# A change to a kernel

A Trainium2 kernel in raw Bass. Each change is traced through the code before it is run; then its result is given, and at the end why.

## The inputs

The reference program's inputs, by name, type and shape:

~~~text
L0_attn_x: float32 [4, 1024, 512]
L0_attn_norm1_w: float32 [512]
L0_attn_wq: float32 [512, 256]
L0_attn_wk: float32 [512, 256]
L0_attn_wv: float32 [512, 512]
L0_attn_w_ig: float32 [512, 8]
L0_attn_b_ig: float32 [8]
L0_attn_w_fg: float32 [512, 8]
L0_attn_b_fg: float32 [8]
L0_attn_w_og: float32 [512, 512]
L0_attn_mh_w: float32 [512]
L0_attn_w_out: float32 [512, 512]
L0_attn_norm2_w: float32 [512]
L0_attn_w_gate: float32 [512, 2048]
L0_attn_w_up: float32 [512, 2048]
L0_attn_w_down: float32 [2048, 512]
L0_ffn_lut: float32 [16]
L0_ffn_gate_idx: int32 [1376, 512]
L0_ffn_up_idx: int32 [1376, 512]
L0_ffn_down_idx: int32 [512, 1376]
~~~

## The kernel

This version passes the check below. Parts that the changes do not touch are left out, as marked.

~~~python
import concourse.bass as bass
from concourse import mybir
from contextlib import ExitStack
import numpy as np
P = 128
D = 512
KT = D // P
H = 8
DQ = 32
DV = 64
VS = DV + 1
G = 2
HG = H // G
BATCH, SEQ = 4, 1024
TOK = 512
NB = TOK // P
HALVES = SEQ // TOK
# ... lines 18 to 20 left out
NM = FF // P
# ... lines 22 to 24 left out
UNITS = NB * G
# ... lines 26 to 39 left out
def plan(kind):
    first, end = span_of(kind)
# ... lines 42 to 76 left out
RW = 72
QSCALE = float(DQ) ** -0.5
class Steps:
    def __init__(self, sem, per_pass, names, credit=0, ahead=0):
        self.sem, self.per_pass, self.names, self.credit, self.ahead = sem, per_pass, names, credit, ahead
# ... lines 82 to 84 left out
        b, half = at
# ... lines 86 to 93 left out
    def __init__(self, sem, per_pass, names, early, credit=0):
# ... lines 95 to 107 left out
        self.down = Steps(sems["pe_down"], per_pass, ["done"], credit=2 + done)
        self.tanh = Steps(sems["act_tanh"], per_pass, ["done"], credit=done)
        self.hid = Steps(sems["act_hid"], per_pass, ["hi"], credit=done)
# ... lines 111 to 113 left out
def program(nc, x, w_attn, w_gates, norm1, b_gates, mh_w, norm2, w_mlp, lut, idx, out):
# ... lines 115 to 117 left out
    with ctx:
        def sb(name, shape, dt=f32):
            return ctx.enter_context(nc.sbuf_tensor(name, shape, dt))
        def sem(name):
            return ctx.enter_context(nc.semaphore(name))
        mlp_parts = nc.dram_tensor("mlp_parts", (NM, P, 6 * D), f32, kind="Internal").ap()
        ghost_parts = nc.dram_tensor("ghost_parts", (NFP, P, 6 * D), f32, kind="Internal").ap()
# ... lines 125 to 127 left out
        mlp_rows = nc.dram_tensor("mlp_rows", (BATCH * SEQ, D), f32, kind="Internal").ap()
        WQ = [sb(f"qk_w_{s}", [P, KT, D], f32r) for s in ("hi", "lo")]
        with nc.sbuf_tensor("look_w", [P, 16, D], f32) as look_w:
# ... lines 131 to 133 left out
        WVO = [sb(f"vo_w_{s}", [P, 2, KT, D], f32r) for s in ("hi", "lo")]
        WO = [sb(f"out_w_{s}", [P, KT, D], f32r) for s in ("hi", "lo")]
# ... lines 136 to 140 left out
        W3 = sb("gud", [P, 2, 3, 2, D], f32r)
        XN = [sb(f"xn_{i}", [P, NB, D]) for i in range(2)]
        XH = [[sb(f"act{i}_{s}", [P, KT, TOK], f32r) for s in ("hi", "lo")] for i in range(2)]
        th = sb("th", [P, TOK])
        hm = sb("hm", [P, TOK])
        HH = [sb(f"hidden_{s}", [P, TOK], f32r) for s in ("hi", "lo")]
        qkT = sb("qkT", [P, 2, G, TOK])
        kn = sb("kn", [P, NB, H * DQ])
        va = sb("va", [P, NB * H * VS + P - VS])
        qbd = sb("qbd", [P, HG, P])
        ar = sb("ar", [P, HG, P])
        ex = sb("ex", [P, HG, P])
        ct = sb("ct", [P, HG, P])
        vw = sb("vw", [P, 2, HG, VS])
        tt = sb("tt", [P, HG, VS])
# ... lines 156 to 161 stand in the diff
        mx = sb("mx", [H, 1 + TOK])
        gcar = sb("gcar", [H, 1])
        rn = sb("rn", [P, NB * RW + G * NB])
        gn = sb("gn", [P, NB, 2 * H])
# ... lines 166 to 170 left out
        mv = sb("mv", [P, NB, 2])
        ve = sb("ve", [P, NB])
        rs = sb("rs", [P, NB])
# ... lines 174 to 179 left out
        bdm = sb("bdm", [P, HG])
# ... lines 181 to 211 left out
        ACC = [ctx.enter_context(nc.psum_tensor(f"acc{i}", [P, D], f32)) for i in range(NB)]
        GB = ctx.enter_context(nc.psum_tensor("gate_bank", [P, TOK], f32))
        UB = ctx.enter_context(nc.psum_tensor("up_bank", [P, TOK], f32))
        A = ctx.enter_context(nc.psum_tensor("bank_a", [P, TOK], f32))
        B = ctx.enter_context(nc.psum_tensor("bank_b", [P, TOK], f32))
        AB = [B, A]
# ... lines 218 to 222 left out
        mlp_lo = [sem(f"mlp_lo_{s}") for s in ("gu", "dn")]
        st_gu = [sem(f"st_gu{i}") for i in range(2)]
        st_dn = [sem(f"st_dn{i}") for i in range(2)]
        vec_copy = sem("vec_copy")
        ld_xt = [sem(f"ld_xt{i}") for i in range(2)]
        st_xt = sem("st_xt")
# ... lines 229 to 234 stand in the diff
        ld_wv = [sem(f"ld_wv{i}") for i in range(2)]
        ld_vo = [sem(f"ld_vo{i}") for i in range(2)]
        st_vo = sem("st_vo")
        ld_idx = [sem(f"ld_idx{i}") for i in range(2)]
# ... lines 239 to 243 left out
        st_x1 = sem("st_x1")
        st_mlp = [sem(f"st_mlp{i}") for i in range(2)]
        st_out = [sem(f"st_out{i}") for i in range(2)]
        pool_const = sem("pool_const")
        vec_const = sem("vec_const")
# ... lines 249 to 254 left out
        sp_passed = sem("sp_passed")
# ... lines 256 to 261 left out
        pe_unit = FirstAhead(sem("pe_unit"), UNITS, ["exponents", "scores", "values", "state"], 2, credit=1)
# ... lines 263 to 272 left out
        act_hoT = Steps(sem("act_hoT"), NB, ["hi"])
        act_h2T = Steps(sem("act_h2T"), NB, ["hi"])
        act_xT = Steps(sem("act_xT"), NB, ["hi"], ahead=NB)
# ... lines 276 to 279 left out
        vec_unit = FirstAhead(sem("vec_unit"), UNITS, ["masked", "weights", "before", "heads", "update", "state"], 1)
        vec_norm = Steps(sem("vec_norm"), NB, ["size", "floor", "inverse", "divided", "squares", "sums", "mean", "scaled", "gated"])
        vec_hoT = Steps(sem("vec_hoT"), NB, ["lo"])
        vec_x1 = Steps(sem("vec_x1"), NB, ["x1", "stats", "mv", "ms", "ms2"])
# ... lines 284 to 291 stand in the diff
        pool_mx = Steps(sem("pool_mx"), NB, ["done"], credit=1)
        act_qbd = Steps(sem("act_qbd"), UNITS, ["h0", "h1", "h2", "h3"])
        pool_vw = Steps(sem("pool_vw"), UNITS, ["done"])
        pool_norm = Steps(sem("pool_norm"), NB, ["root"])
        pool_x1 = Steps(sem("pool_x1"), NB, ["root"])
        pool_ln = Steps(sem("pool_ln"), 1, ["root", "root1"], ahead=1)
        vec_rest = Steps(sem("vec_rest"), 2 * NB, ["done"], credit=1 - BATCH * HALVES * 2 * NB)
# ... lines 299 to 308 left out
        MLP = Tiles(tile_sems, NM, 0)
        GHO = Tiles(tile_sems, NF, BATCH * HALVES * (NM - NF))
        POOL_CONSTS = 14
        IDENT_DONE = 3
        FIRST, SECOND, TAIL = (0, 0), (0, 1), (BATCH, 0)
        def here(at, place):
            return isinstance(at[0], int) and at == place
        def previous(at):
            return at[0], at[1] - 1
# ... lines 318 to 334 left out
        pair = look_w[:, 4:6, :]
# ... lines 336 to 360 left out
        def pick(at, u, even, odd):
            return odd if here(at, FIRST) and u % 2 else even
# ... lines 363 to 370 left out
        def loads(of, at, t):
            b, half = at
            if of is MLP:
                return b * (NM * 16) + ((half * NM + t) // 2 + 1) * 16
            done = BATCH * HALVES * (NM - NF) // 2
            return b * (NF * 16) + (done + (half * NF + t) // 2 + 1) * 16
        def slot(of, at, t):
            return (at[1] * (NM if of is MLP else NF) + t) % 2
        PRE = (0, -1)
        def tiles_left(e, steps, at):
            if not here(at, FIRST):
                e.wait_ge(steps.sem, steps.before(previous(at)))
        def wait(e, steps, at, k, name="done"):
            e.wait_ge(steps.sem, steps.of(at, k, name))
# ... lines 385 to 390 stand in the diff
                sp.sem_inc(ld_dn[z], 16 * NM // 2)
            for dst, src in ((n1[:], norm1), (lt[:], lut), (n2[:], norm2), (gb[:], b_gates), (mhb[:], mh_w)):
                sp.dma_start(dst, src).then_inc(ld_const, 16)
            sp.dma_start(raw_dn[:, 0:KT * 2 * H], w_gates).then_inc(ld_wg, 16)
            def load_w(kind):
                for z in range(2):
                    dst = XN[1][:, 2 * z:2 * z + 2, :].rearrange("p k n -> p (k n)") if kind == 1 else raw_gu[:, z, :]
# ... lines 398 to 402 left out
            def reload_vo(kind):
                for s in range(2):
                    sp.dma_start(w_part(s, kind).rearrange("p k n -> p (k n)").bitcast(f32), vo_parts[kind - 1, s])\
                        .then_inc(ld_vo[kind - 1], 16)
# ... lines 407 to 409 left out
            def store_gu(m):
                z = m % 2
                sp.wait_ge(mlp_lo[0], m + 1)
                sp.dma_start(mlp_parts[m, :, 0:4 * D], W3[:, z, 0:2, :, :].rearrange("p g z n -> p (g z n)").bitcast(f32))\
                    .then_inc(st_gu[z], 16)
            def store_dn(m):
                z = m % 2
                sp.wait_ge(mlp_lo[1], m + 1)
                sp.dma_start(mlp_parts[m, :, 4 * D:6 * D], W3[:, z, 2, :, :].rearrange("p z n -> p (z n)").bitcast(f32))\
                    .then_inc(st_dn[z], 16)
            def load_gu(of, at, t):
                z = slot(of, at, t)
                sp.wait_ge(of.up.sem, of.up.of(at, t, "done") - 2)
                src = (mlp_parts if of is MLP else ghost_parts)[t, :, 0:4 * D]
                sp.dma_start(W3[:, z, 0:2, :, :].rearrange("p g z n -> p (g z n)").bitcast(f32), src).then_inc(ld_gu[z], 16)
            def load_dn(of, at, t):
                z = slot(of, at, t)
                sp.wait_ge(of.down.sem, of.down.of(at, t, "done") - 2)
                src = (mlp_parts if of is MLP else ghost_parts)[t, :, 4 * D:6 * D]
                sp.dma_start(W3[:, z, 2, :, :].rearrange("p z n -> p (z n)").bitcast(f32), src).then_inc(ld_dn[z], 16)
            def rows_of(array, first):
                rows = array[first:first + TOK, :] if isinstance(first, int) else array[bass.ds(first, TOK), :]
                return rows.rearrange("(i p) n -> p i n", p=P)
# ... lines 433 to 436 left out
            def store_chunk(at, n):
                sp.wait_ge(ghost_lo, count(at, PER_PAIR, n + 1))
                sp.sem_inc(sp_passed, 1)
                sp.dma_start(part_of(ghost_parts, at, n, 2 * D), pair.rearrange("p z n -> p (z n)")).then_inc(st_w, 16)
            def store_xt(n, parts):
                for s in range(2):
                    src = parts[s][:, :, :].rearrange("p k n -> p (k n)").bitcast(f32)
                    if isinstance(n, int):
                        dst = xt_parts[n, s]
                    else:
                        dst = xt_parts[bass.ds(n, 1), s].rearrange("a p n -> (a p) n")
                    sp.dma_start(dst, src).then_inc(st_xt, 16)
# ... lines 449 to 460 left out
            wait(sp, vec_ln, FIRST, 0, f"xn{NB - 1}")
            load_mlp(0)
            wait(sp, vec_xT, FIRST, NB - 1, "lo")
            store_xt(1, XH[1])
            wait(sp, vec_x1, FIRST, NB - 1, "x1")
            sp.dma_start(rows_of(x1_rows, 0), XN[0][:]).then_inc(st_x1, 16)
            sp.wait_ge(mlp_lo[1], 1)
            load_mlp(1)
            sp.wait_ge(st_vo, 64)
            wait(sp, pe_o, SECOND, NB - 1)
            for m in (2, 3, 4):
                load_mlp(m)
            def tiles(at):
                b, half = at
# ... lines 475 to 484 stand in the diff
                        if t:
                            store_dn(t - 1)
                        if 2 <= t and t + 3 < NM:
                            load_mlp(t + 3)
                    elif t + 1 < NM:
                        load_gu(MLP, mb, t + 1)
                    elif here(at, TAIL):
                        sp.wait_ge(st_w, (BATCH - 1) * 16 * PER_PAIR)
                        load_gu(GHO, at, 0)
                    else:
# ... lines 495 to 500 stand in the diff
                            reload_vo(1)
                        upto = uppers_by(kind, t) if t == NM - 1 else uppers_by(kind, t - 1) if t else 0
                        while stored < upto:
                            store_chunk(at, stored)
                            stored += 1
                        if t == NM - 1 and kind < 2:
                            pair_stored(sp, at, stored - 1)
                            sp.sem_inc(sp_passed, 1)
                            reload_vo(2)
                    if here(at, TAIL):
                        continue
                    if t == 8:
                        wait(sp, vec_norm, at, NB - 1, "gated")
                        sp.sem_inc(sp_passed, 1)
                        load_next(at)
                    if t == 11:
                        wait(sp, vec_x1, at, NB - 1, "x1")
                        sp.sem_inc(sp_passed, 1)
                        sp.dma_start(rows_of(x1_rows, (b * HALVES + half) * TOK), XN[half][:]).then_inc(st_x1, 16)
                if here(at, TAIL):
                    return
                if here(at, SECOND):
                    store_dn(NM - 1)
                    reload_vo(1)
                    reload_vo(2)
                    for z in range(2):
# ... lines 527 to 549 stand in the diff
                for t in range(NF):
                    if t + 1 < NF:
                        load_gu(GHO, at, t + 1)
                    elif n + 1 < len(blocks):
# ... lines 554 to 557 left out
                    if t in (1, 2) and n + 1 < len(blocks):
                        if t == 1 and n:
                            wait(sp, GHO.up, blocks[n - 1], NF - 1)
                        elif t == 1:
                            wait(sp, MLP.up, (BATCH, -1), NM - 1)
                        load_xt(n + 1, t - 1)
                    if t == 3:
                        if n:
                            wait(sp, vec_out, blocks[n - 1], NB - 1)
                            sp.dma_start(rows_of(out, (n - 1) * TOK), rest[1 - half]).then_inc(st_out[1 - half], 16)
                        else:
                            wait(sp, vec_out, (BATCH, -1), NB - 1)
                            sp.dma_start(rows_of(mlp_rows, (BATCH * HALVES - 1) * TOK), XN[0][:]).then_inc(st_mlp[0], 16)
                    if t == 4:
                        sp.wait_ge(st_out[half], 16 * (n // 2 + 1))
                        sp.dma_start(rest[half], rows_of(x, n * TOK)).then_inc(ld_rest[0], 16)
                    if t == 5:
                        sp.wait_ge(vec_rest.sem, vec_rest.before(at))
                        sp.dma_start(rest[2], rows_of(x1_rows, n * TOK)).then_inc(ld_rest[1], 16)
                    if t == 6:
                        if n == 0:
                            for z in range(2):
                                sp.wait_ge(st_mlp[z], 16 * BATCH)
                        sp.dma_start(rest[3], rows_of(mlp_rows, n * TOK)).then_inc(ld_rest[2], 16)
            last = blocks[-1]
            for i in range(NB):
                first = (BATCH * HALVES - 1) * TOK + i * P
                wait(sp, vec_out, last, i)
# ... lines 586 to 589 left out
        def _(pe):
# ... lines 591 to 593 left out
            def split(dst, lhs, rhs, first=True, last=True):
                for k, (l, r) in enumerate(zip(lhs, rhs)):
                    for n, (a, c) in enumerate(((0, 0), (0, 1), (1, 0))):
                        mm = pe.matmul(dst, l[a], r[c], start=first and k == 0 and n == 0,
                                       stop=last and k == len(lhs) - 1 and n == 2)
                return mm
            def pair(t, *ix):
                return (t[0][ix], t[1][ix])
            S_ = slice(None)
            def toks(i):
                return slice(i * P, (i + 1) * P)
# ... lines 605 to 622 left out
            def transposes(dst, srcs, stage):
                for k, s in enumerate(srcs):
                    mm = pe.transpose(dst[:, k * P:(k + 1) * P], s, ident[:])
# ... lines 626 to 636 left out
            def unit_1(at, u):
# ... lines 638 to 643 left out
                elif here(at, FIRST):
                    if u >= 2:
                        wait(pe, vec_unit, at, u - 2, "heads")
                elif u >= 4 and u % 2 == 1 or u == 3:
                    wait(pe, vec_hoT, at, u // 2 - 1, "lo")
                else:
                    wait(pe, vec_unit, at, u - 1, "heads")
                pe.matmul(pick(at, u, A, ACC[0])[:], AL[:, toks(j)], MX[:, g * HG:(g + 1) * HG, :], start=True, stop=True)\
                    .then_inc(pe_unit.sem, 1)
                wait(pe, act_qbd, at, u, "h3")
                wait(pe, act_qkT, at, NB - 1, "k")
                if here(at, FIRST):
                    if u >= 2:
                        wait(pe, vec_unit, at, u - 2, "update")
                elif u:
                    wait(pe, vec_unit, at, u - 1, "update")
                pe.matmul(pick(at, u, B, ACC[1])[:], qkT[:, 1, g, toks(j)], pick(at, u, qbd, qbd2)[:, :, :], start=True, stop=True)\
                    .then_inc(pe_unit.sem, 1)
            def unit_2(at, u):
                j, g = u // G, u % G
                wait(pe, vec_unit, at, u, "weights")
                if u >= 2:
                    wait(pe, vec_unit, at, u - 2, "state")
                pe.matmul(pick(at, u, B, ACC[1])[:, 0:HG * VS], qkT[:, 0, g, toks(j)], kv[:, g, :, :], start=True, stop=True)
                for h in range(HG):
                    c = (j * H + g * HG + h) * VS
                    mm = pe.matmul(pick(at, u, A, ACC[0])[:, h * P:h * P + VS], pick(at, u, ct, ct2)[:, h, :], va[:, c:c + VS], start=True, stop=True)
                mm.then_inc(pe_unit.sem, 1)
            def unit_3(at, u):
# ... lines 673 to 680 stand in the diff
                    wait(pe, vec_unit, at, min(2 * i + 2, UNITS - 1), "heads")
                elif i and i < NB - 1:
                    wait(pe, vec_hoT, at, i - 1, "lo")
                f = hn[:, :, :].rearrange("p h d -> p (h d)")
                transposes(ho_bank(at, i), [f[:, k * P:(k + 1) * P] for k in range(KT)], pe_hoT)
            def out_proj(at, i):
                wait(pe, vec_hoT, at, NB - 1, "lo")
                if here(at, FIRST):
                    if i == 0:
                        wait(pe, vec_unit, at, UNITS - 1, "update")
                        pe.wait_ge(pool_w, 2)
                elif i == 0:
                    wait(pe, vec_unit, at, UNITS - 1, "update")
                elif i >= 2:
                    wait(pe, vec_x1, at, i - 2, "x1")
                split((ACC[i] if here(at, FIRST) else AB[i % 2])[:], [pair(XH[at[1]], S_, k, toks(i)) for k in range(KT)],
                      [pair(WO, S_, k, S_) for k in range(KT)]).then_inc(pe_out.sem, 1)
# ... lines 698 to 707 left out
            def x_T(at, i, src):
                wait(pe, vec_ln, at, 0, f"xn{i}")
                if here(at, PRE) or here(at, FIRST):
                    if i >= 2:
                        wait(pe, vec_xT, at, i - 2, "lo")
                elif i < 2:
                    wait(pe, vec_h2S, at, i + 2, "scaled")
                else:
                    wait(pe, MLP.gated if i == 2 else MLP.hm, previous(at), NM - 1)
                transposes(xt_bank(at, i), [src[:, i, k * P:(k + 1) * P] for k in range(KT)], pe_xT)
            def gate(of, at, t, act, stage=None):
                z = slot(of, at, t)
                if of is MLP and here(at, FIRST):
                    pe.wait_ge(mlp_lo[0], t + 1)
                else:
                    pe.wait_ge(ld_gu[z], loads(of, at, t))
# ... lines 724 to 727 left out
                if t == 0:
                    if of is MLP:
                        wait(pe, vec_h2T, at, NB - 1, "lo")
                        if not stage:
                            wait(pe, vec_xT, at, NB - 1, "lo")
                    elif here(at, TAIL):
                        wait(pe, vec_xT, previous(at), NB - 1, "lo")
# ... lines 735 to 737 left out
                    pe.sem_inc(pe_passed, 1)
                split(GB[:], [(W3[:, z, 0, 0, toks(k)], W3[:, z, 0, 1, toks(k)]) for k in range(KT)],
                      [pair(act, S_, k, S_) for k in range(KT)]).then_inc(of.gate.sem, 1)
            def up(of, at, t, act, stage=None):
# ... lines 742 to 746 left out
                split(UB[:], [(W3[:, z, 1, 0, toks(k)], W3[:, z, 1, 1, toks(k)]) for k in range(KT)],
                      [pair(act, S_, k, S_) for k in range(KT)]).then_inc(of.up.sem, 1)
            def down(of, at, t, last):
                z = slot(of, at, t)
                if t == 0:
                    pe.wait_ge(vec_out.sem, vec_out.before(at))
                    if here(at, FIRST):
                        wait(pe, vec_h2S, at, NB - 1, "scaled")
                if of is MLP and here(at, FIRST):
# ... lines 756 to 764 stand in the diff
                    pe.wait_ge(vec_w, KT)
                wait(pe, vec_xT, previous(at), NB - 1, "lo")
                tiles_left(pe, MLP.hm, at)
                for k in range(KT):
                    pe.matmul(UB[0:4 * H, :], WG[:, k, :, :], XH[at[1]][0][:, k, :], start=k == 0, stop=False)
                    mm = pe.matmul(UB[0:2 * H, :], WG[:, k, 0, :], XH[at[1]][1][:, k, :], start=False, stop=k == KT - 1)
                mm.then_inc(pe_gates.sem, 1)
                if not isinstance(at[0], int):
                    down(MLP, previous(previous(at)), NM - 1, NM - 1)
                proj(at, 0)
                wait(pe, act_gates, at, 0, "logits")
                pe.sem_inc(pe_passed, 1)
                for i in range(NB):
                    mm = pe.transpose(UB[:, i * 4 * H:(i + 1) * 4 * H], gts[:, toks(i)], ident[0:4 * H, 0:4 * H])
                mm.then_inc(pe_gates.sem, 1)
                proj(at, 1)
                if here(at, SECOND):
# ... lines 782 to 784 left out
                if here(at, SECOND):
# ... lines 786 to 790 left out
                pe.sem_inc(pe_passed, 1)
                for i in range(NB):
                    mm = pe.transpose(UB[0:40, toks(i)], gt[:, i, :], ident[:])
                mm.then_inc(pe_gates.sem, 1)
# ... lines 795 to 804 left out
                pe.sem_inc(pe_passed, 1)
                for i in range(NB):
                    pe.transpose(UB[:, i * RW:(i + 1) * RW], rwe[0:RW, toks(i)], ident[0:RW, 0:RW])
                for g in range(G):
                    c = NB * RW + g * NB
                    mm = pe.matmul(UB[:, c:c + NB], rep[:, g * HG:(g + 1) * HG, :], rwe[0:H, P - 1::P],
                                   start=True, stop=True)
                mm.then_inc(pe_gates.sem, 1)
                for n in range(9, 12):
                    proj(at, n)
            def tiles(at):
                mb = previous(at)
# ... lines 817 to 819 left out
                if stage:
# ... lines 821 to 828 left out
                    fill[9, 0] = [(out_proj, 1)]
                    fill[9, 1] = [(out_proj, 2)]
                    fill[9, 2] = [(out_proj, 3)]
                    fill[10, 0] = [(h2_T, 0), (h2_T, 1)]
# ... lines 833 to 838 stand in the diff
                    for f, a in fill.get((t, 1), []):
                        f(at, a)
                    if stage and t == NM - 1:
                        for i in range(NB):
                            x_T(at, i, XN[1 - at[1]])
                    if t:
                        down(MLP, mb, t - 1, NM - 1)
# ... lines 846 to 848 left out
            for i in range(NB):
                x_T(PRE, i, XN[0])
# ... lines 851 to 861 left out
                        x_T(FIRST, 2 * (u - 4) + i, xn_first)
            front(SECOND)
            tiles(SECOND)
            with pe.Fori(1, BATCH) as b:
# ... lines 866 to 872 stand in the diff
                at = (BATCH + n // HALVES, n % HALVES)
                for t in range(NF):
                    gate(GHO, at, t, XH[at[1]])
                    up(GHO, at, t, XH[at[1]])
                    of, place, k = behind
                    down(of, place, k, NM - 1 if of is MLP else NF - 1)
                    behind = (GHO, at, t)
            down(GHO, at, NF - 1, NF - 1)
        @block.scalar
        def _(act):
            def x_T(at, i):
                wait(act, pe_xT, at, i)
                if not here(at, PRE) and not here(at, FIRST):
                    wait(act, MLP.up, previous(at), NM - 1)
# ... lines 887 to 894 left out
            def hid(of, at, t):
                wait(act, of.hm, at, t)
                act.wait_ge(of.down.sem, of.down.of(at, t, "done") - 1)
                act.activation(HH[0][:], hm[:], ACT.Copy).then_inc(of.hid.sem, 1)
# ... lines 899 to 934 left out
            def look_step(at, n, what):
                first, end = span_of(look_kind(at))
# ... lines 937 to 957 left out
                else:
                    if what == 3:
                        act.wait_ge(look_b0, count(at, PER_PAIR, n + 1))
                    if what == 2 and n >= first + 2:
# ... lines 962 to 965 left out
                if what == "z" and n + 1 < (LEFT if here(at, TAIL) else PER_PAIR):
                    if n:
                        act.wait_ge(look_act, in_act(at, n - 1, "m3"))
                        act.wait_ge(look_b0, count(at, PER_PAIR, n))
                        act.sem_inc(act_passed, 1)
                    load_idx(at, n + 1)
            def upper(at, n):
                act.wait_ge(look_vec, in_vec(at, n, STEPS_V))
# ... lines 974 to 980 stand in the diff
                x_T(PRE, i)
            weights_hi(1)
            act.wait_ge(vec_const, 7)
            def front(at):
# ... lines 985 to 987 left out
                first = here(at, FIRST)
                def split(m):
                    if here(at, SECOND):
                        for part in (0, 1):
                            mlp_hi_(m, part)
# ... lines 993 to 999 left out
                def qk(i):
# ... lines 1001 to 1003 left out
                    else:
                        act.wait_ge(pe_unit.sem, pe_unit.before(at))
# ... lines 1006 to 1120 left out
            def tiles(at):
                mb = previous(at)
# ... lines 1123 to 1130 left out
                for t in range(NM):
# ... lines 1132 to 1145 left out
                    if looks(at) and not stage:
                        if t == 0:
                            for z in range(2):
                                act.wait_ge(ld_vo[z], 32 + 32 * HALVES * (BATCH - 1))
# ... lines 1150 to 1168 left out
            with act.Fori(1, BATCH) as b:
                for half in range(HALVES):
# ... lines 1171 to 1174 left out
            load_idx(TAIL, 0)
            tiles(TAIL)
            for n in range(BATCH * HALVES):
                at = (BATCH + n // HALVES, n % HALVES)
                for t in range(NF):
                    tanh(GHO, at, t)
                    hid(GHO, at, t)
        @block.vector
        def _(dve):
# ... lines 1184 to 1191 stand in the diff
                for i in range(NB):
                    dve.bn_aggr(mv[:, i, :], st6[:, i, :]).then_inc(vec_ln.sem, 1)
                wait(dve, vec_ln, at, 0, f"mv{NB - 1}")
                dve.tensor_scalar(ve[:], mv[:, :, 1], EPS_LN, None, ALU.add).then_inc(vec_ln.sem, 1)
            def ln_square(at):
                wait(dve, pool_ln, at, 0, "root")
                dve.tensor_tensor(ve[:], rs[:], rs[:], ALU.mult).then_inc(vec_ln.sem, 1)
                wait(dve, vec_ln, at, 0, "r2")
                dve.tensor_tensor(ve[:], ve[:], mv[:, :, 1], ALU.mult).then_inc(vec_ln.sem, 1)
                wait(dve, vec_ln, at, 0, "vr")
# ... lines 1202 to 1220 stand in the diff
            ln_stats(PRE, XN[0], 0, 16)
# ... lines 1222 to 1228 stand in the diff
                dve.tensor_tensor(XH[1 - at[1] % 2][1][:, :, i * P:(i + 1) * P], xt_bank(at, i)[:].rearrange("p (k n) -> p k n", k=KT),
# ... lines 1230 to 1235 stand in the diff
                nonlocal n
                n += 1
                ins.then_inc(vec_const, 1)
            const(dve.tensor_reduce(bdm[:], ident[:].rearrange("p (h d) -> p h d", h=HG), AX.X, ALU.add))
            const(dve.tensor_reduce(hm32[:], ident[:].rearrange("p (a d) -> p d a", d=32), AX.X, ALU.add))
            const(dve.tensor_copy(rep[:, :, :], ident[0:H, 0:H].unsqueeze(2).to_broadcast([H, H, DQ])))
            const(dve.tensor_copy(MX[64:64 + H, :, :], ident[64:64 + H, 64:64 + H].unsqueeze(2).to_broadcast([H, H, P])))
            const(dve.tensor_copy(MX[96:96 + H, :, :], ident[96:96 + H, 96:96 + H].unsqueeze(2).to_broadcast([H, H, P])))
            const(dve.tensor_scalar(mhb[:], mhb[:], 0.5, None, ALU.mult))
            const(dve.tensor_tensor(ld[:], lt[:, 1::2], lt[:, 0::2], ALU.subtract))
            weights_lo(1)
# ... lines 1247 to 1260 left out
            def choose(at, n, q):
# ... lines 1262 to 1266 left out
                dve.sem_inc(vec_passed, 1)
                dve.copy_predicated(level_of(n, lower), mask_of(n, k).bitcast(i32), level_of(n, upper)).then_inc(look_vec, 1)
            def gated(of, at, t):
                wait(dve, of.tanh, at, t)
                dve.scalar_tensor_tensor(th[:], th[:], 1.0, GB[:], ALU.add, ALU.mult).then_inc(of.gated.sem, 1)
# ... lines 1272 to 1274 left out
                dve.wait_ge(of.low.sem, of.low.of(at, t, "lo") - 1)
# ... lines 1276 to 1297 left out
            def h2_scale(at, i):
# ... lines 1299 to 1303 left out
                src = ACC[i] if here(at, FIRST) else AB[i % 2]
# ... lines 1305 to 1312 left out
            def front(at):
                b, half = at
                first = here(at, FIRST)
# ... lines 1316 to 1401 left out
            def unit_1(at, u):
                wait(dve, pe_unit, at, u, "exponents")
# ... lines 1404 to 1415 left out
                dve.tensor_tensor(pick(at, u, ar, ar2)[:, :, :],
                                  pick(at, u, A, ACC[0])[:].rearrange("p (h n) -> p h n", h=HG),
                                  maskd[:].unsqueeze(1).to_broadcast([P, HG, P]), ALU.min)\
                    .then_inc(vec_unit.sem, 1)
            def weights(at, u):
                wait(dve, act_unit, at, u, "exp")
                wait(dve, pe_unit, at, u, "scores")
                dve.tensor_tensor(pick(at, u, ct, ct2)[:, :, :],
                                  pick(at, u, B, ACC[1])[:].rearrange("p (h n) -> p h n", h=HG),
                                  pick(at, u, ex, ex2)[:, :, :], ALU.mult).then_inc(vec_unit.sem, 1)
            def unit_2(at, u):
                j, g = u // G, u % G
                wait(dve, pe_unit, at, u, "values")
                if u:
                    wait(dve, vec_unit, at, u - 1, "state")
                dve.tensor_tensor(tt[:, :, :], pick(at, u, B, ACC[1])[:, 0:HG * VS].rearrange("p (h n) -> p h n", h=HG),
                                  factor(j, 0, g * HG, HG, VS), ALU.mult).then_inc(vec_unit.sem, 1)
                wait(dve, vec_unit, at, u, "before")
                dve.tensor_tensor(hr[:, g * HG:(g + 1) * HG, :],
                                  pick(at, u, A, ACC[0])[:].rearrange("p (h n) -> p h n", h=HG)[:, :, 0:VS],
                                  tt[:, :, :], ALU.add).then_inc(vec_unit.sem, 1)
            def unit_3(at, u):
# ... lines 1438 to 1450 stand in the diff
                wait(dve, vec_unit, at, 2 * j + 1, "heads")
                dve.scalar_tensor_tensor(nm[:], hr[:, :, DV], -1.0, hr[:, :, DV], ALU.mult, ALU.max)\
                    .then_inc(vec_norm.sem, 1)
                wait(dve, vec_norm, at, j, "size")
                dve.tensor_tensor(nm[:], nm[:], rn[:, c:c + H], ALU.max).then_inc(vec_norm.sem, 1)
                wait(dve, vec_norm, at, j, "floor")
                dve.reciprocal(sm[:], nm[:]).then_inc(vec_norm.sem, 1)
                wait(dve, vec_norm, at, j, "inverse")
                if j:
                    wait(dve, pe_hoT, at, j - 1)
                dve.tensor_tensor(hn[:, :, :], hr[:, :, 0:DV], sm[:].unsqueeze(2).to_broadcast([P, H, DV]),
                                  ALU.mult).then_inc(vec_norm.sem, 1)
                wait(dve, vec_norm, at, j, "divided")
                wait(dve, act_unit, at, min(2 * j + 2, UNITS - 1) if here(at, FIRST) else 2 * j + 1, "exp")
                dve.tensor_tensor(squares[:, :, :], hn[:, :, :], hn[:, :, :], ALU.mult).then_inc(vec_norm.sem, 1)
                wait(dve, vec_norm, at, j, "squares")
                dve.tensor_reduce(nm[:], squares[:, :, :], AX.X, ALU.add).then_inc(vec_norm.sem, 1)
                wait(dve, vec_norm, at, j, "sums")
                dve.tensor_scalar(sm[:], nm[:], 1 / DV, EPS_RMS, ALU.mult, ALU.add).then_inc(vec_norm.sem, 1)
            def norm_2(at, j):
                wait(dve, pool_norm, at, j, "root")
                dve.tensor_tensor(hn[:, :, :], hn[:, :, :], rh[:].unsqueeze(2).to_broadcast([P, H, DV]),
                                  ALU.mult).then_inc(vec_norm.sem, 1)
                wait(dve, vec_norm, at, j, "scaled")
                wait(dve, vec_o, at, NB - 1)
                dve.tensor_tensor(hn[:, :, :], hn[:, :, :], og(at[1])[:, j, :].rearrange("p (h d) -> p h d", h=H),
                                  ALU.mult).then_inc(vec_norm.sem, 1)
            def ho_T(at, j):
                wait(dve, act_hoT, at, j, "hi")
                dve.tensor_tensor(XH[at[1]][1][:, :, j * P:(j + 1) * P], ho_bank(at, j)[:].rearrange("p (k n) -> p k n", k=KT),
                                  XH[at[1]][0][:, :, j * P:(j + 1) * P].bitcast(f32), ALU.subtract)\
                    .then_inc(vec_hoT.sem, 1)
# ... lines 1483 to 1489 stand in the diff
                unit_1(at, 0)
                for u in range(UNITS):
                    if u + 1 < UNITS:
                        unit_1(at, u + 1)
                    weights(at, u)
                    if u in (2, 4, 6):
                        norm_1(at, u // 2 - 1)
# ... lines 1497 to 1515 left out
                for i in range(NB):
                    dve.tensor_copy(XN[1][:, i, :], xn_first[:, i, :]).then_inc(vec_copy, 1)
            def tiles(at):
                b, half = at
                mb = previous(at)
# ... lines 1521 to 1523 left out
                for t in range(NM):
# ... lines 1525 to 1546 left out
                    product(MLP, mb, t)
                    if not stage and t == 0:
                        for z in range(2):
                            dve.wait_ge(ld_vo[z], 32 + 32 * HALVES * (BATCH - 1))
# ... lines 1551 to 1553 left out
                        h2_scale(at, 3)
                        h2_lo(at, 2)
                        h2_lo(at, 3)
                    if stage and t < UNITS:
# ... lines 1558 to 1567 stand in the diff
                    if stage and t == 8:
                        ho_T(at, NB - 1)
                    if stage and t == 9:
                        h2_(at, 0)
# ... lines 1572 to 1576 left out
                    if stage:
                        if t == 11:
                            ln_stats(at, XN[1 - half], 1 - half, b * 16 + (16 + 16 * half))
# ... lines 1580 to 1587 left out
                wait(dve, MLP.down, mb, NM - 1)
                dve.wait_ge(st_x1, b * (16 * HALVES) + (16 * half + 16))
                for i in range(NB):
                    dve.tensor_copy(XN[half][:, i, :], ACC[i][:]).then_inc(vec_out.sem, 1)
            def add_ghosts(at):
                half = at[1] % 2
                wait(dve, GHO.down, at, NF - 1)
                wait(dve, vec_rest, at, 2 * NB - 1)
                for i in range(NB):
                    dve.tensor_tensor(rest[half][:, i, :], rest[half][:, i, :], ACC[i][:], ALU.add).then_inc(vec_out.sem, 1)
# ... lines 1598 to 1631 left out
        def _(pool):
# ... lines 1633 to 1674 left out
            def mlp_lo_(m, part):
                z = m % 2
                pool.wait_ge(mlp_hi[part], m + 1)
                for g in (2,) if part else (0, 1):
                    ins = pool.tensor_tensor(W3[:, z, g, 1, :], raw_part(m)[:, g, :], W3[:, z, g, 0, :].bitcast(f32),
                                             ALU.subtract)
                ins.then_inc(mlp_lo[part], 1)
# ... lines 1682 to 1688 left out
            def hid(of, at, t):
# ... lines 1690 to 1733 left out
            def tiles(at):
                mb = previous(at)
# ... lines 1736 to 1738 left out
                if here(at, SECOND):
                    for m in (0, 1):
                        for part in (0, 1):
                            mlp_lo_(m, part)
                if stage:
                    mx_(at, 0)
                for t in range(NM):
                    if stage and t in (2, 4, 6, 8):
                        norm_root(at, t // 2 - 1)
                    if t:
                        hid(MLP, mb, t - 1)
                    if stage:
                        if t < UNITS:
                            vw_(at, t)
                        if here(at, SECOND) and 1 <= t < NM - 1:
# ... lines 1754 to 1766 stand in the diff
                            lower(at, n)
                            done += 1
                    if stage:
                        if t == 12:
# ... lines 1771 to 1773 left out
                hid(MLP, mb, NM - 1)
            units_first()
            tiles(SECOND)
            with pool.Fori(1, BATCH) as b:
                for half in range(HALVES):
                    tiles((b, half))
            wait(pool, pe_unit, (BATCH, -1), UNITS - 1, "state")
# ... lines 1781 to 1826 left out
~~~

## The check

Each version is built for the chip and then run in the instruction-level simulator with its race detector on. The run must end, and the outputs must be finite and agree with the reference within bounds. A version can fail by a data race, a semaphore race, a deadlock, NaN or inf, wrong values, a read of memory that it has not written, or a refusal by the build. The simulator fills memory that was never written with NaN and refuses most reads of bytes that still belong to an earlier tile.

## Change 1, to the kernel above

~~~diff
--- before.py
+++ after.py
@@ -156,6 +156,7 @@
         hr = sb("hr", [P, H, VS])
         hn = sb("hn", [P, H, DV])
         kv = sb("kv", [P, G, HG, VS])
+        kvc = sb("kvc", [P, G, VS])
         MX = sb("MX", [P, H, P], f32r)
         AL = sb("AL", [P, TOK], f32r)
         mhl = sb("mhl", [P, TOK])
@@ -229,6 +230,7 @@
         ghost_hi = sem("ghost_hi")
         ghost_lo = sem("ghost_lo")
         ld_x = [sem(f"ld_x{i}") for i in range(2)]
+        ld_first = [sem(f"ld_first{i}") for i in range(NB)]
         ld_rest = [sem(f"ld_rest{i}") for i in range(3)]
         ld_wg = sem("ld_wg")
         ld_wr = [sem(f"ld_wr{i}") for i in range(2)]
@@ -284,8 +286,8 @@
         vec_h2 = Steps(sem("vec_h2"), NB, ["done"])
         vec_h2S = Steps(sem("vec_h2S"), NB, ["scaled"])
         vec_h2T = Steps(sem("vec_h2T"), NB, ["lo"], credit=1)
-        LN = [f"stats{i}" for i in range(NB)] + [f"mv{i}" for i in range(NB)] + ["ve", "r2", "vr", "ve1", "r1q", "r1h"] \
-            + [f"xn{i}" for i in range(NB)]
+        LN = [f"stats{i}" for i in range(NB)] + [f"mv{i}" for i in range(NB)] + ["ve", "r2", "vr", "ve1"] \
+            + [f"xn{i}" for i in range(NB)] + ["r1q", "r1h"]
         vec_ln = Steps(sem("vec_ln"), 1, LN, ahead=1)
         vec_xT = Steps(sem("vec_xT"), NB, ["lo"], ahead=NB)
         vec_out = Steps(sem("vec_out"), NB, ["done"], credit=1)
@@ -385,6 +387,7 @@
         block = ctx.enter_context(nc.Block())
         @block.sync
         def _(sp):
+            sp.sem_inc(ld_x[0], 16)
             for z in range(2):
                 sp.sem_inc(st_out[z], 16)
                 sp.sem_inc(ld_gu[z], 16 * NM // 2)
@@ -475,10 +478,6 @@
                 mb = previous(at)
                 kind = look_kind(at)
                 stored = span_of(kind)[0]
-                if not here(at, TAIL) and not here(at, SECOND):
-                    wait(sp, vec_xT, mb, NB - 1, "lo")
-                    sp.sem_inc(sp_passed, 1)
-                    store_xt(b * HALVES + half, XH[half])
                 for t in range(NM):
                     if here(at, SECOND):
                         store_gu(t)
@@ -495,6 +494,15 @@
                         load_gu(MLP, at, 0)
                     if not here(at, SECOND):
                         load_dn(MLP, mb, t)
+                    if t == 0 and not here(at, SECOND):
+                        wait(sp, vec_out, previous(mb), NB - 1)
+                        sp.sem_inc(sp_passed, 1)
+                        first = (b * HALVES + half) * TOK + -2 * TOK
+                        sp.dma_start(rows_of(mlp_rows, first), XN[1 - half][:]).then_inc(st_mlp[1 - half], 16)
+                        if not here(at, TAIL):
+                            wait(sp, vec_xT, mb, NB - 1, "lo")
+                            sp.sem_inc(sp_passed, 1)
+                            store_xt(b * HALVES + half, XH[half])
                     if looks(at):
                         if t == NM - 1 and kind < 2:
                             sp.wait_ge(look_vec, in_vec(at, span_of(kind)[1] - 1, STEPS_V))
@@ -527,23 +535,19 @@
                         sp.wait_ge(st_gu[z], 16 * NM // 2)
                         sp.wait_ge(st_dn[z], 16 * NM // 2)
                     load_gu(MLP, at, 0)
-                wait(sp, vec_out, mb, NB - 1)
-                sp.sem_inc(sp_passed, 1)
-                first = (b * HALVES + half) * TOK + -TOK
-                sp.dma_start(rows_of(mlp_rows, first), XN[half][:]).then_inc(st_mlp[half], 16)
             tiles(SECOND)
             with sp.Fori(1, BATCH) as b:
                 for half in range(HALVES):
                     tiles((b, half))
-            for z in range(2):
-                sp.wait_ge(ld_vo[z], 32 + 32 * HALVES * (BATCH - 1))
-            sp.wait_ge(st_xt, 32 * (BATCH * HALVES - 1))
-            sp.wait_ge(st_x1, 16 * BATCH * HALVES)
             tiles(TAIL)
             sp.wait_ge(st_w, 16 * ((BATCH - 1) * PER_PAIR + LEFT))
             sp.wait_ge(pool_pad, 1)
             pad = INTER - (NF - 1) * P
             sp.dma_start(ghost_parts[NF - 1, pad:P, 4 * D:6 * D], va[pad:P, 0:2 * D]).then_inc(st_pad, 16)
+            for z in range(2):
+                sp.wait_ge(ld_vo[z], 32 + 32 * HALVES * (BATCH - 1))
+            sp.wait_ge(st_xt, 32 * (BATCH * HALVES - 1))
+            sp.wait_ge(st_x1, 16 * BATCH * HALVES)
             blocks = [(BATCH + n // HALVES, n % HALVES) for n in range(BATCH * HALVES)]
             for n, at in enumerate(blocks):
                 half = at[1]
@@ -673,8 +677,10 @@
                 j, g = u // G, u % G
                 wait(pe, vec_unit, at, u, "before")
                 wait(pe, pool_vw, at, u)
-                pe.matmul(pick(at, u, B, ACC[1])[:, 0:HG * VS], kn[:, j, g * P:(g + 1) * P], vw[:, u % 2, :, :], start=True, stop=True)\
-                    .then_inc(pe_unit.sem, 1)
+                for h in range(HG):
+                    mm = pe.matmul(pick(at, u, B, ACC[1])[h * DQ:(h + 1) * DQ, 0:VS], kn[:, j, g * P + h * DQ:g * P + (h + 1) * DQ],
+                                   vw[:, u % 2, h, :], start=True, stop=True, tile_position=(0, h * DQ))
+                mm.then_inc(pe_unit.sem, 1)
             def ho_T(at, i):
                 wait(pe, vec_norm, at, i, "gated")
                 if not here(at, FIRST):
@@ -756,9 +762,13 @@
                     pe.wait_ge(mlp_lo[1], t + 1)
                 else:
                     pe.wait_ge(ld_dn[z], loads(of, at, t))
+                wait(pe, of.hid, at, t, "hi")
+                for i in range(NB):
+                    for n in range(2):
+                        pe.matmul(ACC[i][:], HH[0][:, toks(i)], W3[:, z, 2, n, :], start=t == 0 and n == 0, stop=False)
                 wait(pe, of.low, at, t, "lo")
                 for i in range(NB):
-                    mm = split(ACC[i][:], [pair(HH, S_, toks(i))], [(W3[:, z, 2, 0, :], W3[:, z, 2, 1, :])], first=t == 0, last=t == last)
+                    mm = pe.matmul(ACC[i][:], HH[1][:, toks(i)], W3[:, z, 2, 0, :], start=False, stop=t == last)
                 mm.then_inc(of.down.sem, 1)
             def front(at):
                 if here(at, FIRST):
@@ -833,6 +843,8 @@
                     fill[10, 1] = [(h2_T, 2), (h2_T, 3)]
                 for t in range(NM):
                     gate(MLP, mb, t, act, stage)
+                    if t == 0 and not stage:
+                        down(MLP, previous(mb), NM - 1, NM - 1)
                     for f, a in fill.get((t, 0), []):
                         f(at, a)
                     up(MLP, mb, t, act, stage)
@@ -866,7 +878,6 @@
                 for half in range(HALVES):
                     front((b, half))
                     tiles((b, half))
-            down(MLP, (BATCH, -2), NM - 1, NM - 1)
             tiles(TAIL)
             behind = (MLP, (BATCH, -1), NM - 1)
             for n in range(BATCH * HALVES):
@@ -974,7 +985,8 @@
                 if n > span_of(look_kind(at))[0]:
                     pair_stored(act, at, n - 1)
                 act.activation(pair[:, 0, :].bitcast(f32r), level_of(n, 2), ACT.Copy).then_inc(ghost_hi, 1)
-            act.dma_start(XN[0][:], x[0:TOK, :].rearrange("(i p) n -> p i n", p=P)).then_inc(ld_x[0], 16)
+            for i in range(NB):
+                act.dma_start(XN[0][:, i, :], x[i * P:(i + 1) * P, :]).then_inc(ld_first[i], 16)
             gates_hi()
             weights_hi(0)
             for i in range(NB):
@@ -1184,8 +1196,11 @@
             for steps in (vec_out, vec_h2T, vec_rest, MLP.hm, MLP.gated):
                 dve.sem_inc(steps.sem, 1)
             def ln_stats(at, xs, par, loads):
-                dve.wait_ge(ld_x[par], loads)
+                if not here(at, PRE):
+                    dve.wait_ge(ld_x[par], loads)
                 for i in range(NB):
+                    if here(at, PRE):
+                        dve.wait_ge(ld_first[i], 16)
                     dve.bn_stats(st6[:, i, :], xs[:, i, :]).then_inc(vec_ln.sem, 1)
                 wait(dve, vec_ln, at, 0, f"stats{NB - 1}")
                 dve.sem_inc(vec_passed, 1)
@@ -1202,19 +1217,19 @@
                 dve.tensor_scalar(ve[:], ve[:], EPS_RMS, None, ALU.add).then_inc(vec_ln.sem, 1)
             def ln_apply(at, xs, par, src=None):
                 src = xs if src is None else src
+                for i in range(NB):
+                    dve.tensor_scalar(xs[:, i, :], src[:, i, :], mv[:, i, 0:1], rs[:, i:i + 1], ALU.subtract, ALU.mult)\
+                        .then_inc(vec_ln.sem, 1)
                 wait(dve, pool_ln, at, 0, "root1")
                 dve.tensor_scalar(r1[par][:, 1, :], r1[par][:, 0, :], QSCALE, None, ALU.mult).then_inc(vec_ln.sem, 1)
                 dve.tensor_scalar(r1[par][:, 2, :], r1[par][:, 0, :], 0.5, None, ALU.mult).then_inc(vec_ln.sem, 1)
-                for i in range(NB):
-                    dve.tensor_scalar(xs[:, i, :], src[:, i, :], mv[:, i, 0:1], rs[:, i:i + 1], ALU.subtract, ALU.mult)\
-                        .then_inc(vec_ln.sem, 1)
             def gates_lo():
                 for k in range(KT):
                     dve.wait_ge(act_w, k + 1)
                     dve.scalar_tensor_tensor(WG[:, k, 1, :], raw_dn[:, k * 2 * H:(k + 1) * 2 * H], n1[:, k:k + 1],
                                              WG[:, k, 0, :].bitcast(f32), ALU.mult, ALU.subtract).then_inc(vec_w, 1)
-            def weights_lo(kind):
-                for k in range(KT):
+            def weights_lo(kind, ks=range(KT)):
+                for k in ks:
                     dve.wait_ge(act_w, (kind + 1) * KT + k + 1)
                     dve.scalar_tensor_tensor(w_part(1, kind)[:, k, :], raw_w(kind, k), n1[:, k:k + 1],
                                              w_part(0, kind)[:, k, :].bitcast(f32), ALU.mult, ALU.subtract).then_inc(vec_w, 1)
@@ -1222,7 +1237,6 @@
             dve.wait_ge(ld_const, 16 * 5)
             gates_lo()
             ln_square(PRE)
-            weights_lo(0)
             ln_apply(PRE, XN[0], 0)
             def x_T(at, i):
                 wait(dve, act_xT, at, i, "hi")
@@ -1230,6 +1244,7 @@
                                   XH[1 - at[1] % 2][0][:, :, i * P:(i + 1) * P].bitcast(f32), ALU.subtract).then_inc(vec_xT.sem, 1)
             for i in range(NB):
                 x_T(PRE, i)
+                weights_lo(0, [i])
             dve.wait_ge(pool_const, POOL_CONSTS)
             n = 0
             def const(ins):
@@ -1438,13 +1453,12 @@
                 j, g = u // G, u % G
                 wait(dve, pe_unit, at, u, "state")
                 wait(dve, vec_unit, at, u, "heads")
-                dve.tensor_tensor(tt[:, :, :], pick(at, u, B, ACC[1])[:, 0:HG * VS].rearrange("p (h n) -> p h n", h=HG),
-                                  bdm[:].unsqueeze(2).to_broadcast([P, HG, VS]), ALU.mult)\
-                    .then_inc(vec_unit.sem, 1)
+                c = NB * RW + g * NB + j
+                dve.scalar_tensor_tensor(kvc[:, g, :], kvc[:, g, :], rn[:, c:c + 1], pick(at, u, B, ACC[1])[:, 0:VS],
+                                         ALU.mult, ALU.add).then_inc(vec_unit.sem, 1)
                 wait(dve, vec_unit, at, u, "update")
-                c = NB * RW + g * NB + j
-                dve.scalar_tensor_tensor(kv[:, g, :, :], kv[:, g, :, :], rn[:, c:c + 1], tt[:, :, :],
-                                         ALU.mult, ALU.add).then_inc(vec_unit.sem, 1)
+                dve.tensor_tensor(kv[:, g, :, :], kvc[:, g, :].unsqueeze(1).to_broadcast([P, HG, VS]),
+                                  bdm[:].unsqueeze(2).to_broadcast([P, HG, VS]), ALU.mult).then_inc(vec_unit.sem, 1)
             def norm_1(at, j):
                 c = j * RW + 64
                 squares = sq2 if here(at, FIRST) and j == NB - 1 else sq
@@ -1483,7 +1497,8 @@
             def clear_state(at):
                 dve.wait_ge(pe_unit.sem, pe_unit.before(at))
                 dve.memset(kv[:, :, :, :], 0.0).then_inc(vec_const, 1)
-                dve.wait_ge(vec_const, at[0] * 1 + (8))
+                dve.memset(kvc[:, :, :], 0.0).then_inc(vec_const, 1)
+                dve.wait_ge(vec_const, at[0] * 2 + (9))
             def units_first():
                 at = FIRST
                 clear_state(at)
@@ -1558,10 +1573,10 @@
                         if t in (2, 4, 6):
                             norm_2(at, t // 2 - 1)
                         unit_2(at, t)
+                        if t % 2:
+                            norm_1(at, t // 2)
                         if looks(at):
                             look_up(at, steps_taken(half, t))
-                        if t % 2:
-                            norm_1(at, t // 2)
                         unit_3(at, t)
                         if t in (2, 4, 6):
                             ho_T(at, t // 2 - 1)
@@ -1754,13 +1769,13 @@
                             mlp_lo_(t + 1, 0)
                         if t in (1, 3, 5):
                             mx_(at, t // 2 + 1)
-                        if here(at, SECOND) and t >= 2:
-                            mlp_lo_(t, 1)
                         if t in (9, 10):
                             x1_root(at, 0 if t == 9 else 3)
                         if t == 9:
                             x1_root(at, 1)
                             x1_root(at, 2)
+                        if here(at, SECOND) and t >= 2:
+                            mlp_lo_(t, 1)
                     if looks(at):
                         kind = look_kind(at)
                         for n in range(span_of(kind)[0] + done, uppers_by(kind, t)):
~~~

### Trace

1. The hunks in order.
- `kvc` [P, G, VS] is added: 2·65·4 = 520 bytes per partition.
- `ld_first[0..3]` are added: four semaphores.
- `LN`: `r1q`, `r1h` move behind `xn0..3`; still 18 names.
- `sp.sem_inc(ld_x[0], 16)` is added at the head of the sync queue.
- The sync `store_xt` moves from before the tile loop into t == 0; the `mlp_rows` store moves from the end of a tile pass to t == 0 of the next.
- The waits on `ld_vo`, `st_xt`, `st_x1` move behind `tiles(TAIL)`.
- State matmul: one [128, 260] product becomes four [32, 65] products in B or ACC[1].
- `down` is opened into hi products, then lo products, with a wait on `of.hid`.
- The last `down` before TAIL moves inside TAIL, after `gate` at t == 0.
- The first x load is split into four DMAs; `ln_stats` waits on them.
- `ln_apply` writes xn before r1.
- `weights_lo(0)` is interleaved with `x_T(PRE, i)`.
- `unit_3` on vector uses `kvc`; `clear_state` also clears it.
- `norm_1` moves before `look_up`; pool `mlp_lo_(t, 1)` moves after `x1_root`.

2. `kvc`, arithmetic. Are 65 columns enough? The old code took all of B[:, 0:260], masked it with `bdm`, then added to `kv` times `rn[:, c]`. `bdm[p, h]` is a sum of `ident` over a 32-wide group, 1 only at h = p // 32. So partition p kept only head p // 32, and the new product for h writes exactly B[32h:32h+32, 0:65] from `kn[:, j, g*P+32h : +32]` and `vw[:, u%2, h, :]`. The decay `rn[:, c:c+1]` is per partition, so it applies equally to the compact form. `kv` is then `kvc` broadcast times `bdm`: the same numbers.

3. Is the tiled matmul legal? The output starts at partitions 0, 32, 64, 96, and `tile_position=(0, h * DQ)` gives the same columns; K is 128 from partition 0. Each has `start=True`. The Trainium skill's PSUM page makes the cleared region the bank times the written quadrants, so four starts in four quadrants do not clear each other. `mm.then_inc` sits on the last; the TensorE page says matmuls complete in program order. All 128 rows of columns 0:65 are written before vector reads them.

4. Hazards on B and `kvc`. The state matmuls overwrite the "values" result, and `wait(pe, vec_unit, at, u, "before")` covers its reader. The next scores matmul in B waits for "update"; "update" is now the instruction that reads PSUM, and "state" reads only SBUF. The new `scalar_tensor_tensor` has one PSUM input, which is legal. `kvc` is written at "update" and read at "state" after `wait(dve, vec_unit, at, u, "update")`. At u + 2 the vector wait on "heads" is a later count than "state" of u. PE reads `kv` at u after "state" of u - 2; its rewrite at u waits for `pe_unit` "state", issued after that read. Closed.

5. First read of `kvc`. `clear_state` memsets it. Seven `const` increments plus two clears give 9 at batch 0, and 9 + 2b later: `at[0] * 2 + (9)`. `act.wait_ge(vec_const, 7)` still means the seven constants. Other waits on `vec_const`, if any, lie in lines left out.

6. `ld_x[0]` and `ld_first`. The old first load gave `ld_x[0]` its first 16; the sync increment replaces it, so a later wait of 32 still needs the next real load. For PRE, stats i waits `ld_first[i]` at 16, which one DMA on its own semaphore supplies. After all four stats, `XN[0]` is wholly present.

7. `LN` order. Issued: stats 0-3, mv 0-3, ve, r2, vr, ve1, xn 0-3, r1q, r1h, matching the names. xn reads `rs`, which pool's "root" writes; `ln_square` waits for "root" before `ln_apply`. Could a reader of `r1` have leaned on an xn wait? PE's projections first wait for `vec_xT` "lo", and vector issues those subtractions after r1h on a queue the PSUM page calls strict FIFO. A reader behind the projections is therefore behind r1h too; the readers themselves are in lines left out.

8. `weights_lo(0, [i])` waits `act_w` 5 to 8. Act issues `weights_hi(0)` before its `x_T(PRE, i)`, so no cycle forms. `vec_w` still counts gates, kind 0, kind 1.

9. The `mlp_rows` store. At (1, 0): `previous(mb)` = (1, -2), which is block 0; `first` = (2 - 2)·512 = 0; source `XN[1]`, which `tiles(SECOND)` wrote from ACC. At (1, 1): block 1 from `XN[0]`, row 512. At TAIL: row 6·512 from `XN[1]`. Block 7 remains in the ghost loop. `st_mlp[1]` gets b = 1..4, four stores; `st_mlp[0]` gets three plus the ghost-loop one: both reach 64 = `16 * BATCH`. The refill `load_next` is at t == 8, behind t == 0 in the same queue.

10. Does sync block itself at t == 0? The store waits on `vec_out` of (b, half - 2), which needs the last `down` of that block. PE issues it in `front`, after `vec_xT` of the previous pass. Its `load_dn` was issued at t = NM - 1 of the previous pass, and t == 0 first issues `load_gu(mb, 1)` and `load_dn(mb, 0)`, whose own thresholds reach back only to the previous up NM - 1 and down NM - 2. Nothing in that chain needs `store_xt`.

11. TAIL. PE now does `gate(mb, 0)` and then `down((4, -2), NM - 1)`. Can the gate need that down? Its weights come from `load_gu(MLP, at, 0)` at the end of (3, 1). It also waits for `vec_xT` of (3, 1). In a loop pass, `front` already waits for `vec_xT` of the previous pass before the corresponding down, so vector must produce `vec_xT` before its end-of-pass wait on `MLP.down`; the same body runs for (3, 1). GB depends on `gated`, not on down. Afterwards the down releases `vec_out`, which sync waits for at t == 0. No cycle. The definition of `stage` is left out; its uses fit "not TAIL", and every non-TAIL loop pass has the down in `front`.

12. The moved `ld_vo`, `st_xt`, `st_x1` waits. Act and vector wait on `ld_vo` themselves at t == 0 of TAIL. The copies into `XN[half]` wait on `st_x1`. The `load_xt` overwrite of `XH` comes in the ghost loop, after the moved waits.

13. `down`. The products are HH0·W0, HH0·W1, HH1·W0: the same three. `start` falls on the first into each ACC at t = 0, `stop` on the last. The hi products wait on `of.hid`, the lo ones on `of.low`. Act's `hid` for t + 1 waits for down t, so HH[0] stays stable.

14. Reorders. `norm_1` at t = 3 waits for `pe_hoT` 0, which follows `norm_2(0)` at t = 2; it does not need `look_up`. Pool at t = 9: `x1_root(2)` needs `out_proj(2)` after up(9), which needs `mlp_lo_(9, 0)` from t = 8; down(8) needs `mlp_lo_(8, 1)`, also from t = 8. At t = 10, `x1_root(3)` follows `out_proj(3)` in `fill[9, 2]`, and gate(10) uses `mlp_lo_(10, 0)`, which precedes the roots at t = 9. No printed cycle.

15. Weighing. No printed line shows a fault. The riskiest new access is the compact read of B into `kvc`; it closes by the quadrant-wise starts, `mm.then_inc`, and the next scores wait on "update". Residual risk lies in unseen readers of `r1`, unseen waits on `vec_const`, and 520 bytes of SBUF whose total cannot be formed. The forecast is a pass.

Verdict before the run: it passes the check (chance of passing: 80 in 100).

### Result

The version failed with a data race.

~~~text
RaceCondition: Single-core race (core 0)
READ(gud) without proper synchronization with prior op WRITE(gud) which is Pool instruction #130, but this READ is only synchronized with Pool instructions through #129.
Prior Instruction I-16826 :  PL TensorTensor wait:S[mlp_hi_dn]>=16 out=[dt.float32r@gud_set+5632:[[6144, 128], [1, 512]]] in=[dt.float32@raw_mlp_set+5632:[[6144, 128], [1, 512]], dt.float32@gud_set+5120:[[6144, 128], [1, 512]]] op=AluOpType.subtract  update:S[mlp_lo_dn]++1
Current Instruction I-2859 :  PE Matmult out=[dt.float32@acc0_set:[[512, 128], [1, 512]]] in=[dt.float32r@gud_set+5632:[[6144, 128], [1, 512]], dt.float32r@hidden_hi_set:[[512, 128], [1, 128]]] start_tensor_calc=False stop_tensor_calc=False tile_size=(128, 128) tile_position=(0, 0) 
~~~

## Trying a fix

PE reads `gud` at 5632 = 3072 + 2048 + 512, which is `W3[:, 1, 2, 1, :]`. Pool #130 writes it in `mlp_lo_(15, 1)`, since it waits for `mlp_hi_dn` 16; the PE read is ordered only through Pool #129. Block 0's last `down` runs in `front` with place (b, -2), so `here(at, FIRST)` is false and the wait on `mlp_lo[1]` is skipped. With NM likely 16, `loads` at b = 1 gives 256 - 128 = 128, the initial credit of `ld_dn[1]`. The wait on `of.low`, likely raised by Pool's later `hid`, used to cover both weight halves; the opened `down` reads `HH[0]` times `W3[..., 1, :]` before it. PE must wait for all NM low parts before this call. Other FIRST tiles take the `mlp_lo` branch; the TAIL and ghost calls wait for real loads.

~~~diff
--- before.py
+++ after.py
@@ -781,4 +781,5 @@
                 mm.then_inc(pe_gates.sem, 1)
                 if not isinstance(at[0], int):
+                    pe.wait_ge(mlp_lo[1], NM)
                     down(MLP, previous(previous(at)), NM - 1, NM - 1)
                 proj(at, 0)
~~~

`mlp_lo[1]` reaches NM with Pool's write for m = NM - 1, so the first hi product is now ordered after it. The count is never lowered in a printed line, so the wait holds at once in later passes. A deadlock is unlikely: the same `down` waits for the low half anyway, which Pool computes after that write. No space or semaphore is added. The remaining risk is a second fault among the many moved lines that this race hid. Chance of passing: 79 in 100.

The patched version passed the check.

The run confirms that the added wait cures the race and shows no second fault; the patched version was not run on a chip. The whole change is kept. Only the overlap of block 0's last n = 0 products with Pool's final subtraction is given up, and they read nothing from it. That Pool's `hid` raises `of.low`, on which the forecast's deadlock argument also rests, is a guess at left-out lines. No other printed place needs mending.

## Why change 1 failed

The rule is that a read on one engine of bytes that another engine writes must be ordered after that write's completion by semaphore waits, directly or through later instructions that are themselves ordered after the write. It is in the message and in the Trainium skill's architecture page. Before the change, `wait(pe, of.low, at, t, "lo")` stood ahead of every product of `down` and probably gave that order, since Pool issues `hid(MLP, mb, NM - 1)` after `mlp_lo_(15, 1)`. A chip can read stale weights too; not run.

The trace in hindsight. Step 13 went wrong. It lists "HH0·W0, HH0·W1, HH1·W0: the same three" and settles the waits by "The hi products wait on `of.hid`, the lo ones on `of.low`". It checked only `HH`, and assumed that the weight operand was ready. It never asked who writes `W3[:, z, 2, 1, :]` or what the passed wait on `of.low` had been ordering besides `HH[1]`.

Step 14 traced `mlp_lo_(8, 1)` but stopped before m = 15, the one tile of block 0 whose `down` runs with a symbolic place. Evaluating `loads` at (1, -2) and setting it beside `16 * NM // 2` shows that no load or Pool result stands behind that wait.

Step 10 is also false at the first trip. It says of the last `down` that "Its `load_dn` was issued at t = NM - 1 of the previous pass", but before (1, 0) the previous pass is SECOND, where `if not here(at, SECOND):` skips `load_dn`. Block 0's tile 15 gets the low half of its weights from Pool, and the patched version waits for exactly that.

Step 15's "No printed line shows a fault" is false as well: the printed `down`, `loads` and credit on `ld_dn` leave the moved product `HH[0]` times `W3[:, 1, 2, 1, :]` with no printed wait for Pool's write. Its list of remaining risks leaves this read out.

To carry over. When a change lets part of a matmul group start on an earlier semaphore, check every operand's writer against the remaining waits, weights as well as activations. Evaluate symbolic loop thresholds at the first trip, where a credit given in advance may already meet them.
